# A change to a kernel

A Trainium2 kernel in raw Bass. Each change is traced through the code before it is run; then its result is given, and at the end why.

## The inputs

The reference program's inputs, by name, type and shape:

~~~text
L0_attn_x: float32 [4, 1024, 128]
L0_attn_qkv_w: float32 [128, 16, 192]
L0_attn_qkv_b: float32 [16, 192]
L0_attn_out_w: float32 [16, 64, 128]
L0_attn_out_b: float32 [128]
L0_ffn_w_gate: int32 [384, 128]
L0_ffn_w_up: int32 [384, 128]
L0_ffn_w_down: int32 [128, 384]
L1_attn_ln_w: float32 [128]
L1_attn_ln_b: float32 [128]
L1_attn_w_slow: float32 [128, 3088]
L1_attn_w_out: float32 [1024, 128]
L1_ffn_Wg: float32 [128, 8]
L1_ffn_W1: float32 [8, 128, 256]
L1_ffn_b1: float32 [8, 256]
L1_ffn_W2: float32 [8, 256, 128]
L1_ffn_b2: float32 [8, 128]
~~~

## The kernel

This version passes the check below. Parts that the changes do not touch are left out, as marked.

~~~python
from contextlib import ExitStack
import concourse.bass as bass
from concourse import mybir
F32 = mybir.dt.float32
F32R = mybir.dt.float32r
BF16 = mybir.dt.bfloat16
I32 = mybir.dt.int32
ALU = mybir.AluOpType
ACT = mybir.ActivationFunctionType
AX = mybir.AxisListType
P = 128
E = 128
B, S = 4, 1024
ROWS = S // P
H, D = 16, 64
PAIRS = H // 2
HID = 384
NHID = HID // P
X, XH, NXB = 8, 256, 2
TOP = 2
QG = 2
GB = ROWS // QG
# ... lines 23 to 27 left out
CREDIT = 1
SCORES = 2 * ROWS
FLIPS = GB + 2 * GB
def flips_before(qb):
    return qb if qb < GB else GB + 2 * (qb - GB)
def block_kernel(nc, x, qkv_w, qkv_b, out_w, out_b, w_gate, w_up, w_down, ln_w, ln_b, w_slow, w_out,
                 Wg, W1, b1, W2, b2, out):
    top = ExitStack()
    with top:
        def sem(name):
            return top.enter_context(nc.semaphore(name))
# ... lines 39 to 42 left out
        pair = [psum("pair0", [P, 1024]), psum("pair1", [P, 1024])]
# ... lines 44 to 46 left out
        x1 = sbuf("x1", [P, B, ROWS, E])
        ident = sbuf("ident", [P, P])
        columns = sbuf("columns", [P, COLUMNS])
        minus_half = sbuf("minus_half", [P, ROWS])
        eps = sbuf("eps", [P, ROWS])
        slow_sb = sbuf("slow_sb", [P, 3, H * D])
        beta_w = sbuf("beta_w", [P, H])
        wout_sb = sbuf("wout_sb", [P, PAIRS, E])
# ... lines 55 to 57 left out
        kept = pair, flip, accum, misc, x1, ident, columns, minus_half, eps
        late = slow_sb, beta_w, wout_sb, wg_sb, b2_sb, late_loaded
# ... lines 60 to 62 left out
def layer0(nc, sem, sbuf, kept, x, qkv_w, qkv_b, out_w, out_b, w_gate, w_up, w_down, ln_w, ln_b, w_slow, w_out, Wg, b1, b2, late):
    pair, flip, accum, misc, x1, ident, columns, minus_half, eps = kept
    slow_sb, beta_w, wout_sb, wg_sb, b2_sb, late_loaded = late
    bq8, bk = columns[:, 0:H], columns[:, H:2 * H]
    ctx = ExitStack()
    with ctx:
        def sb(name, shape, dt=F32):
            return sbuf(name, shape, dt, ctx)
# ... lines 71 to 75 left out
        outw_sb = sb("outw_sb", [P, PAIRS, E])
# ... lines 77 to 79 left out
        xn_all = sb("xn_all", [P, B, ROWS, E])
        xn = sb("xn", [P, ROWS, E])
        xnT = sb("xnT", [P, S])
        stats = sb("stats", [P, ROWS, 6])
        mv = sb("mv", [P, ROWS, 2])
        rstd = sb("rstd", [P, ROWS])
# ... lines 86 to 90 left out
        v_sb = sb("v_sb", [P, ROWS, 2 * D])
# ... lines 92 to 97 left out
        probs_T = sb("probs_T", [P, 2, ROWS, 512])
        att_T = sb("att_T", [P, PAIRS, S])
# ... lines 100 to 135 left out
        with nc.Block() as block:
            @block.sync
            def _(sp):
# ... lines 139 to 153 left out
                with sp.Fori(0, B) as b:
                    with sp.Fori(0, PAIRS) as n:
                        sp.wait_ge(v_made, b * PAIRS + n + CREDIT)
# ... lines 157 to 161 left out
            def _(pool):
# ... lines 163 to 186 left out
                pool.dma_start(wout_sb[:], w_out.rearrange("(n p) e -> p n e", p=P)).then_inc(late_loaded, 16)
                pool.dma_start(wg_sb[:], Wg).then_inc(late_loaded, 16)
                pool.dma_start(b2_sb[:], b2).then_inc(late_loaded, 16)
                with pool.Fori(0, B) as b:
# ... lines 191 to 193 left out
                    pool.tensor_tensor(xn[:], xn_all[:, bass.ds(b, 1), :, :].rearrange("p a r e -> p (a r) e"),
                                       zero[:].unsqueeze(1).broadcast_to([P, ROWS, E]), ALU.add).then_inc(xn_placed, 1)
                    pool.wait_ge(small_loaded, 32)
                    pool.tensor_tensor(x1[:, bass.ds(b, 1), :, :].rearrange("p a r e -> p (a r) e"),
                                       x1[:, bass.ds(b, 1), :, :].rearrange("p a r e -> p (a r) e"),
                                       outb_bc[:].unsqueeze(1).broadcast_to([P, ROWS, E]), ALU.add).then_inc(xob_ready, 1)
                    with pool.Fori(0, PAIRS) as n:
                        pool.wait_ge(pair_loaded, 80 * (b * PAIRS + n + 1))
# ... lines 202 to 205 left out
            def _(act):
# ... lines 207 to 209 left out
                def keep_part(it, n, h, c):
# ... lines 211 to 213 left out
                    act.activation((q_st, k_hi)[c][h][:], pair[h][:], ACT.Identity, bias=bias[:, bass.ds(2 * n + h, 1)]
                                   ).then_inc(hi_kept, 1)
                def softmax(it, qb, h):
                    i = 2 * qb + h
                    act.wait_ge(max_ready, it * SCORES + i + 1)
                    act.activation(probs[:, h, qb % 2, 0:P * (qb + 1)], pair[h][:, columns_of(qb)], ACT.Exp,
                                   bias=neg_max[:, i:i + 1], accum_out=row_sum[:, i:i + 1]).then_inc(probs_ready, 1)
                def keep_flip(it, qb, h):
# ... lines 222 to 225 left out
                    act.activation(probs_T[:, h, key0 + lo:key0 + qb + 1, at:at + P],
                                   flip[1][:, 0:P * (qb + 1 - lo)].rearrange("p (k q) -> p k q", q=P),
                                   ACT.Copy).then_inc(flip1_kept, 1)
                def keep_recip(it, g):
                    act.wait_ge(recip_flipped, it * QG + g + 1 + CREDIT)
                    act.wait_ge(att_kept, it * QG + g + CREDIT)
                    act.activation(recip_T[:], misc[:], ACT.Copy).then_inc(recipT_kept, 1)
# ... lines 233 to 236 left out
                def unit(it, n, more):
# ... lines 238 to 250 left out
                    for qb in range(5, ROWS - 1):
# ... lines 252 to 254 left out
                    for h in range(2):
                        if more:
                            keep_part(it + 1, n + 1, h, 0)
                        keep_flip(it, ROWS - 1, h)
# ... lines 259 to 264 left out
                with act.Fori(0, B) as b:
                    act.wait_ge(xn_flipped1, b + 1 + CREDIT)
                    act.activation(xnT[:, 512:1024], flip[1][:], ACT.Copy).then_inc(xnT_act, 1)
                    for c in range(2):
                        for h in range(2):
                            keep_part(b * PAIRS, 0, h, c)
                    for j in range(NHID):
                        act.wait_ge(gate_ready, b * NHID + j + 1)
                        act.wait_ge(hid_kept, b * NHID + j + CREDIT)
                        act.activation(act_gate[:], pair[0][:], ACT.Silu).then_inc(silu_ready, 1)
                    begin(b * PAIRS)
                    with act.Fori(0, PAIRS - 1) as n:
                        unit(b * PAIRS + n, n, True)
                    unit(b * PAIRS + PAIRS - 1, PAIRS - 1, False)
            @block.vector
            def _(dve):
# ... lines 281 to 286 left out
                with dve.Fori(0, B) as b:
                    dve.wait_ge(x_loaded, 16 * B)
                    rows = [x1[:, bass.ds(b, 1), r, :].rearrange("p a e -> p (a e)") for r in range(ROWS)]
                    for r in range(ROWS):
# ... lines 291 to 294 left out
                    for r in range(ROWS):
# ... lines 296 to 298 left out
                    for r in range(ROWS):
# ... lines 300 to 305 left out
                dve.tensor_copy(gate_T[:], pair[0][:, 0:HID]).then_inc(setup_copied, 1)
                dve.tensor_copy(up_T[:], pair[0][:, HID:2 * HID]).then_inc(setup_copied, 1)
                dve.tensor_copy(down_T[:], pair[1][:, 0:HID]).then_inc(setup_copied, 1)
                dve.tensor_copy(columns[:], pair[1][:, 512:512 + COLUMNS]).then_inc(setup_copied, 1)
# ... lines 310 to 313 left out
                def keep_rest(it, n, h, c):
# ... lines 315 to 317 left out
                    dve.scalar_tensor_tensor((q_st, k_lo)[c][h][rows, :], pair[h][rows, :], bias[rows, bass.ds(2 * n + h, 1)],
                                             (q_st, k_hi)[c][h][rows, :].bitcast(F32), ALU.add, ALU.subtract
                                             ).then_inc(lo_kept, 1)
                def maximum(it, qb, h):
                    i = 2 * qb + h
                    dve.wait_ge(scores_ready, it * SCORES + i + 1)
                    dve.tensor_reduce(out=neg_max[:, i:i + 1], in_=pair[h][:, columns_of(qb)], axis=AX.X,
# ... lines 325 to 352 left out
                def unit(it, n, more):
# ... lines 354 to 367 left out
                    for qb in range(5, ROWS - 1):
# ... lines 369 to 371 left out
                    for h in range(2):
                        if more:
                            keep_rest(it + 1, n + 1, h, 0)
                        keep_flip(it, ROWS - 1, h)
# ... lines 376 to 382 left out
                with dve.Fori(0, B) as b:
                    dve.wait_ge(xn_flipped0, b + 1)
                    dve.tensor_copy(xnT[:, 0:512], flip[0][:]).then_inc(xnT_dve, 1)
                    for c in range(2):
                        for h in range(2):
                            keep_rest(b * PAIRS, 0, h, c)
                    for j in range(NHID):
                        dve.wait_ge(silu_ready, b * NHID + j + 1)
                        dve.wait_ge(up_ready, b * NHID + j + 1)
                        dve.tensor_tensor(hid_T[:, j, :], pair[1][:], act_gate[:], ALU.mult).then_inc(hid_kept, 1)
                    begin(b * PAIRS, 0)
                    with dve.Fori(0, PAIRS - 1) as n:
                        unit(b * PAIRS + n, n, True)
                    unit(b * PAIRS + PAIRS - 1, PAIRS - 1, False)
# ... lines 397 to 402 left out
            def _(pe):
# ... lines 404 to 409 left out
                for w in range(2):
                    for j in range(NHID):
                        pe.transpose(pair[0][:, w * HID + j * P:w * HID + (j + 1) * P], raw_f[:, w, j * P:(j + 1) * P], ident[:])
                for j in range(NHID):
                    pe.transpose(pair[1][:, j * P:(j + 1) * P], raw_f[:, 2, j * P:(j + 1) * P], ident[:])
                pe.transpose(pair[1][:, 512:512 + COLUMNS], stage[:], ident[0:COLUMNS, 0:COLUMNS]).then_inc(setup_flipped, 1)
                pe.wait_ge(mask_made, 2)
                pe.wait_ge(setup_copied, 4)
                def project(it, h, c):
                    if c:
                        pe.wait_ge(lo_kept, 4 * it + h + 1)
                    for half in range(2):
                        last = pe.matmul(pair[h][:, 512 * half:512 * (half + 1)],
# ... lines 423 to 425 left out
                def project_values(it):
                    for r in range(ROWS):
# ... lines 428 to 430 left out
                def score(it, qb, h):
# ... lines 432 to 439 left out
                    for lo in range(0, L, 512):
                        w = max(2 * P, min(512, L - lo))
                        for k, part in enumerate((k_hi, k_lo)):
                            pe.matmul(pair[h][:, at + lo:at + lo + w], lhsT=q_st[h][:, P * qb:P * (qb + 1)],
                                      rhs=part[h][:, lo:lo + w], start=k == 0, stop=k == 1 and lo + 512 < L)
                    pe.matmul(pair[h][:, at + L - P:at + L], lhsT=ident_bf[:], rhs=mask[:], start=False, stop=True
                              ).then_inc(scores_ready, 1)
                def flip_probs(it, qb, h):
# ... lines 448 to 450 left out
                    for f, before, lo, hi in todo:
                        pe.wait_ge((flip0_kept, flip1_kept)[f], before)
# ... lines 453 to 463 left out
                def weigh(it, g):
                    done = it * FLIPS + flips_before(GB * (g + 1)) + CREDIT
                    pe.wait_ge(flip0_kept, done)
                    pe.wait_ge(flip1_kept, done)
# ... lines 468 to 480 left out
                def unit(it, more):
# ... lines 482 to 498 left out
                    for qb in range(5, ROWS - 1):
# ... lines 500 to 504 left out
                    for h in range(2):
                        if more:
                            pe.wait_ge(probs_ready, it * SCORES + 2 * (ROWS - 1) + h + 1 + CREDIT)
                            project(it + 1, h, 0)
                        flip_probs(it, ROWS - 1, h)
# ... lines 510 to 517 left out
                with pe.Fori(0, B) as b:
                    pe.wait_ge(xn_placed, b + 1)
                    pe.wait_ge(x1_kept, 2 * b + CREDIT)
                    for r in range(ROWS):
# ... lines 522 to 527 left out
                    pe.wait_ge(q_scaled, b * PAIRS + 1)
                    for c in range(2):
                        for h in range(2):
                            project(b * PAIRS, h, c)
                    for j in range(NHID):
                        for h, w_T in enumerate((gate_T, up_T)):
                            if j == 0:
                                pe.wait_ge(lo_kept, 4 * PAIRS * b + 2 + h + 1)
# ... lines 536 to 539 left out
                            for half in range(2):
                                last = pe.matmul(pair[h][:, 512 * half:512 * (half + 1)], lhsT=w_T[:, P * j:P * (j + 1)],
# ... lines 542 to 545 left out
                    begin(b * PAIRS)
                    with pe.Fori(0, PAIRS - 1) as n:
                        unit(b * PAIRS + n, True)
                    unit(b * PAIRS + PAIRS - 1, False)
                    pe.wait_ge(outw_loaded, 16)
                    pe.wait_ge(att_kept, (b + 1) * PAIRS * QG + CREDIT)
                    for r in range(ROWS):
                        dst = flip[r // GB][:, P * (r % GB):P * (r % GB + 1)]
                        for n2 in range(PAIRS):
                            pe.matmul(dst, lhsT=att_T[:, n2, P * r:P * (r + 1)], rhs=outw_sb[:, n2, :], start=n2 == 0, stop=False)
                        for j in range(NHID):
                            last = pe.matmul(dst, lhsT=hid_T[:, j, P * r:P * (r + 1)], rhs=down_T[:, P * j:P * (j + 1)],
                                             start=False, stop=j == NHID - 1)
                        if r % GB == GB - 1:
                            last.then_inc(branch_ready, 1)
def layer1(nc, sem, sbuf, kept, W1, W2, late, out):
    pair, flip, accum, misc, x1, ident, columns, minus_half, eps = kept
    slow_sb, beta_w, wout_sb, wg_sb, b2_sb, late_loaded = late
    b1_col, lnw_col, lnb_col = columns[:, 2 * H:2 * H + X * NXB], columns[:, COLUMNS - 2:COLUMNS - 1], columns[:, COLUMNS - 1:COLUMNS]
    HD = H * D
    PARTS = 3 * B
    XS = X // B
    PRODS = 2 * B - 1
    SUMS = B - 1
    STEPS = SUMS * (SUMS + 1) // 2 - SUMS
    HALVES = 2 * B
    ctx = ExitStack()
    with ctx:
        def sb(name, shape, dt=F32):
            return sbuf(name, shape, dt, ctx)
        w1_sb = sb("w1_sb", [P, X, XH])
        w2_sb = sb("w2_sb", [P, X, NXB, E])
        experts_loaded = sem("experts_loaded")
        stats1 = sb("stats1", [P, B, 6])
        mv_n, mv_h = sb("mv_n", [P, B, 2]), sb("mv_h", [P, B, 2])
        rstd_n, rstd_h = sb("rstd_n", [P, B]), sb("rstd_h", [P, B])
        nrm = sb("nrm", [P, B, E])
        hat = sb("hat", [P, B, E])
        nrm_T = sb("nrm_T", [P, B * P])
        h_T = sb("h_T", [P, B * P])
        small = sb("small", [P, B * (H + X)])
        sig = sb("sig", [P, 2, B * H])
        beta = sb("beta", [P, B, H])
        gate = sb("gate", [P, B, X])
        stat4 = sb("stat4", [P, 4, B])
        above = sb("above", [P, B, X, X])
        equal = sb("equal", [P, B, X, X])
        earlier = sb("earlier", [P, X, X])
        rank = sb("rank", [P, B, X])
        score = sb("score", [P, B, X])
        score_T = sb("score_T", [X, B * P])
        e_buf = sb("e_buf", [P, 2, HD])
# ... lines 598 to 603 stand in the diff
        kk = sb("kk", [P, B, H])
        qk = sb("qk", [P, B, H])
        U = sb("U", [P, B, B, H])
# ... lines 607 to 613 stand in the diff
        inv_step, varn_step = sem("inv_step"), sem("varn_step")
        varn_ready, rstdn_ready, varh_ready, rstdh_ready = sem("varn_ready"), sem("rstdn_ready"), sem("varh_ready"), sem("rstdh_ready")
        nrm_ready, hat_ready, resid_ready = sem("nrm_ready"), sem("hat_ready"), sem("resid_ready")
        nrm_flipped, hat_flipped, nrmT_kept, hT_kept = sem("nrm_flipped"), sem("hat_flipped"), sem("nrmT_kept"), sem("hT_kept")
        small_made, small_kept, beta_low, beta_exp = sem("small_made"), sem("small_kept"), sem("beta_low"), sem("beta_exp")
# ... lines 619 to 625 stand in the diff
        terms_ready, sum_step, sum_ready = sem("terms_ready"), sem("sum_step"), sem("sum_ready")
        out_flipped, outT_kept = sem("out_flipped"), sem("outT_kept")
        attn_ready, fin_ready, stored = sem("attn_ready"), sem("fin_ready"), sem("stored")
        out_v = out.rearrange("s (t p) e -> t p s e", p=P)
        def heads(ap):
            return ap.rearrange("p (h d) -> p h d", h=H)
        def rows_of(t):
            return x1[:, :, bass.ds(t, 1), :].rearrange("p s a e -> p s (a e)")
        def row_of(t, s):
            return x1[:, s, bass.ds(t, 1), :].rearrange("p a e -> p (a e)")
        def tiles(engine, body):
            body(0, True, False)
            with engine.Fori(1, ROWS - 1) as t:
                body(t, False, False)
            body(ROWS - 1, False, True)
        with nc.Block() as block:
            @block.sync
            def _(sp):
                sp.dma_start(w1_sb[:], W1.rearrange("x e h -> e x h")).then_inc(experts_loaded, 16)
                sp.dma_start(w2_sb[:], W2.rearrange("x (j p) e -> p x j e", p=P)).then_inc(experts_loaded, 16)
                with sp.Fori(0, ROWS) as t:
                    sp.wait_ge(fin_ready, t + 1)
                    sp.dma_start(out_v[t], rows_of(t)).then_inc(stored, 16)
                sp.wait_ge(stored, 16 * ROWS)
            @block.gpsimd
            def _(pool):
                pool.memset(earlier[:], 1.0).then_inc(earlier_step, 1)
                pool.wait_ge(earlier_step, 1)
                pool.affine_select(out=earlier[:], in_=earlier[:], compare_op=ALU.is_gt, fill=0.0, base=0,
                                   pattern=[[1, X], [-1, X]], channel_multiplier=0).then_inc(earlier_made, 1)
                def deviation(t, mv, rstd, ready, step, done):
                    pool.wait_ge(ready, t + 1)
                    pool.tensor_tensor(rstd[:], mv[:, :, 1], eps[:, 0:B], ALU.add).then_inc(varn_step, 1)
                    pool.wait_ge(varn_step, 2 * t + step)
                    pool.tensor_tensor(rstd[:], rstd[:], minus_half[:, 0:B], ALU.pow).then_inc(done, 1)
                def norm_deviation(t):
                    deviation(t, mv_n, rstd_n, varn_ready, 1, rstdn_ready)
                def hat_deviation(t):
# ... lines 664 to 668 left out
                def products(t, s, first):
                    dst = prod[s % 2]
                    pool.wait_ge(qk_kept, 2 * (B * t + s + 1))
                    if s >= 2 or not first:
                        pool.wait_ge(prod_used, B * t + s - 1)
                    if s:
                        pool.tensor_tensor(dst[:, 0:s, :], ks[:, 0:s, :],
                                           ks[:, s:s + 1, :].broadcast_to([P, s, HD]), ALU.mult).then_inc(prod_ready, 1)
                    pool.tensor_tensor(dst[:, s:2 * s + 1, :], ks[:, 0:s + 1, :],
                                       qs[:, s % 2:s % 2 + 1, :].broadcast_to([P, s + 1, HD]), ALU.mult).then_inc(prod_ready, 1)
# ... lines 679 to 694 left out
                    products(t, 1, first)
                    products(t, 2, first)
                    if not last:
                        hat_deviation(t + 1)
                    sums(t, 1)
                    products(t, 3, first)
                    if not last:
                        residual(t + 1)
                norm_deviation(0)
                hat_deviation(0)
                residual(0)
                tiles(pool, tile)
                sums(ROWS - 1, 2)
                sums(ROWS - 1, 3)
            @block.scalar
            def _(act):
                def begin(t):
                    act.wait_ge(nrm_flipped, t + 1)
                    act.activation(nrm_T[:], flip[0][:], ACT.Copy).then_inc(nrmT_kept, 1)
                    act.wait_ge(hat_flipped, t + 1)
                    act.activation(h_T[:], flip[1][:], ACT.Identity, bias=lnb_col, scale=lnw_col).then_inc(hT_kept, 1)
                    act.wait_ge(small_made, t + 1)
                    act.activation(small[:], flip[0][:, 0:B * (H + X)], ACT.Copy).then_inc(small_kept, 1)
                    act.wait_ge(small_kept, t + 1)
                    act.activation(sig[:, 0, :], small[:, 0:B * H], ACT.Relu, scale=-1.0).then_inc(beta_low, 1)
                    act.activation(sig[:, 1, :], small[:, 0:B * H], ACT.Abs).then_inc(beta_low, 1)
                    act.wait_ge(beta_low, 2 * t + 2)
                    act.activation(sig[:], sig[:], ACT.Exp, scale=-1.0).then_inc(beta_exp, 1)
                    act.wait_ge(logit_ready, t + 1)
                    act.activation(gate[:], gate[:], ACT.Exp).then_inc(gate_exp, 1)
                def exps(t, s, first):
                    for k in range(2):
                        act.wait_ge(part_ready, PARTS * t + 3 * s + k + 1)
                        if s or not first:
                            act.wait_ge(qk_kept, 2 * (B * t + s - 1) + k + 1)
                        act.activation(e_buf[:, k, :], pair[(3 * s + k) % 2][:], ACT.Relu, scale=-1.0).then_inc(low_ready, 1)
                        act.wait_ge(low_ready, 2 * (B * t + s) + k + 1)
# ... lines 732 to 740 stand in the diff
                        if e >= 2 or not first:
                            act.wait_ge(y_ready, X * t + e - 1)
                        act.activation(hid[:, e % 2, j, :], flip[j][:], ACT.Relu,
                                       bias=b1_col[:, NXB * e + j:NXB * e + j + 1]).then_inc(hid_kept, 1)
# ... lines 745 to 751 stand in the diff
                    if not first:
                        act.wait_ge(attn_ready, t)
                    act.activation(score_T[:], flip[1][0:X, :], ACT.Copy).then_inc(scoreT_kept, 1)
                def tile(t, first, last):
                    for s in range(B):
                        keep_values(t, s, first)
                        if s < B - 1:
                            exps(t, s + 1, first)
                        relus(t, XS * s + 1, first)
                        if s < B - 1:
                            relus(t, XS * (s + 1), first)
                        if s == 2:
                            keep_scores(t, first)
                        if s >= 2:
                            keep_out(t, s - 2)
                        elif not first:
                            keep_out(t - 1, s + 2)
                    if not last:
                        begin(t + 1)
                        exps(t + 1, 0, False)
                        relus(t + 1, 0, False)
                begin(0)
                exps(0, 0, True)
                relus(0, 0, True)
                tiles(act, tile)
                for r in range(2, B):
                    keep_out(ROWS - 1, r)
            @block.vector
# ... lines 780 to 792 stand in the diff
                        last = dve.bn_stats(stats1[:, s, :], src(s))
                    last.then_inc(norm_step, 1)
                    dve.wait_ge(norm_step, 2 * t + step)
                    dve.memset(eps[:, 0:B], EPS)
                    for s in range(B):
                        last = dve.bn_aggr(mv[:, s, :], stats1[:, s, :])
                    last.then_inc(ready, 1)
                def normalise(src, dst, mv, rstd, rstd_ready, done, t):
                    dve.wait_ge(rstd_ready, t + 1)
                    for s in range(B):
                        last = dve.tensor_scalar(dst[:, s, :], src(s), mv[:, s, 0:1], rstd[:, s:s + 1],
                                                 ALU.subtract, ALU.mult)
                    last.then_inc(done, 1)
                def norm_statistics(t):
                    statistics(lambda s: row_of(t, s), mv_n, 1, varn_ready, t)
                def norm(t):
                    normalise(lambda s: row_of(t, s), nrm, mv_n, rstd_n, rstdn_ready, nrm_ready, t)
                    dve.wait_ge(nrm_ready, t + 1)
                    statistics(lambda s: nrm[:, s, :], mv_h, 2, varh_ready, t)
# ... lines 812 to 818 stand in the diff
                    logits = small[:, B * H:B * (H + X)].rearrange("p (s x) -> p s x", s=B)
                    dve.wait_ge(small_kept, t + 1)
                    link(dve.tensor_reduce(out=mx, in_=logits, axis=AX.X, op=ALU.max))
                    dve.tensor_tensor(gate[:], logits, over(mx), ALU.subtract).then_inc(logit_ready, 1)
                    dve.wait_ge(beta_exp, t + 1)
                    link(dve.tensor_scalar(sig[:, 1, :], sig[:, 1, :], 1.0, None, ALU.add))
                    link(dve.reciprocal(sig[:, 1, :], sig[:, 1, :]))
                    link(dve.tensor_tensor(beta[:].rearrange("p s h -> p (s h)"), sig[:, 0, :], sig[:, 1, :], ALU.mult))
                    dve.wait_ge(gate_exp, t + 1)
                    link(dve.tensor_reduce(out=total, in_=gate[:], axis=AX.X, op=ALU.add))
                    link(dve.reciprocal(inv, total))
                    link(dve.tensor_tensor(gate[:], gate[:], over(inv), ALU.mult))
                    mine = gate[:].unsqueeze(3).broadcast_to([P, B, X, X])
                    other = gate[:].unsqueeze(2).broadcast_to([P, B, X, X])
                    dve.tensor_tensor(above[:], other, mine, ALU.is_gt)
                    link(dve.tensor_tensor(equal[:], other, mine, ALU.is_equal))
                    dve.wait_ge(earlier_made, 1)
                    link(dve.tensor_tensor(equal[:], equal[:], earlier[:].unsqueeze(1).broadcast_to([P, B, X, X]), ALU.mult))
                    link(dve.tensor_tensor(above[:], above[:], equal[:], ALU.add))
                    link(dve.tensor_reduce(out=rank[:], in_=above[:], axis=AX.X, op=ALU.add))
                    link(dve.scalar_tensor_tensor(rank[:], rank[:], float(TOP), gate[:], ALU.is_lt, ALU.mult))
                    link(dve.tensor_reduce(out=top_sum, in_=rank[:], axis=AX.X, op=ALU.add))
# ... lines 841 to 848 stand in the diff
                def invert(t, s):
                    base = 3 * (B * t + s)
                    dve.wait_ge(qk_kept, 2 * (B * t + s + 1))
                    dve.tensor_reduce(out=inv_qk[:, s, 0, :], in_=heads(qs[:, s % 2, :]), axis=AX.X, op=ALU.add)
                    dve.tensor_reduce(out=inv_qk[:, s, 1, :], in_=heads(ks[:, s, :]), axis=AX.X, op=ALU.add).then_inc(inv_step, 1)
                    dve.wait_ge(inv_step, base + 1)
                    dve.reciprocal(inv_qk[:, s, :, :], inv_qk[:, s, :, :]).then_inc(inv_step, 1)
                    dve.wait_ge(inv_step, base + 2)
                    dve.tensor_tensor(U[:, s, s, :], inv_qk[:, s, 1, :], beta[:, s, :], ALU.mult).then_inc(inv_step, 1)
                    dve.wait_ge(inv_step, base + 3)
                    dve.scalar_tensor_tensor(decay[:, s, :], inv_qk[:, s, 1, :], -1.0, U[:, s, s, :], ALU.mult, ALU.mult)
                def gather(t, e):
                    dve.wait_ge(y_ready, X * t + e + 1)
                    if e == 0:
                        dve.wait_ge(resid_ready, t + 1)
                    for s in range(B):
# ... lines 865 to 871 stand in the diff
                        dve.tensor_reduce(out=kk[:, 0:r, :], in_=src[:, 0:r, :].rearrange("p s (h d) -> p s h d", h=H),
# ... lines 873 to 878 stand in the diff
                                               kk[:, 0:r, :].unsqueeze(2).broadcast_to([P, r, r, H]), ALU.mult))
                        if r > 1:
                            link(dve.tensor_reduce(out=U[:, r, 0:r, :], in_=tmp[:, 0:r, 0:r, :].rearrange("p s u h -> p u h s"),
                                                   axis=AX.X, op=ALU.add))
                        link(dve.tensor_tensor(U[:, r, 0:r, :], U[:, r, 0:r, :] if r > 1 else tmp[:, 0, 0:1, :],
                                               decay[:, r:r + 1, :].broadcast_to([P, r, H]), ALU.mult))
                    n = r + 1
                    link(dve.tensor_tensor(tmp[:, 0:n, 0:n, :], U[:, 0:n, 0:n, :],
                                           qk[:, 0:n, :].unsqueeze(2).broadcast_to([P, n, n, H]), ALU.mult))
                    if r:
                        link(dve.tensor_reduce(out=M[:, 0:n, :], in_=tmp[:, 0:n, 0:n, :].rearrange("p s u h -> p u h s"),
                                               axis=AX.X, op=ALU.add))
                    link(dve.tensor_tensor(M[:, 0:n, :], M[:, 0:n, :] if r else tmp[:, 0, 0:1, :],
# ... lines 892 to 898 stand in the diff
                                      vs[:, 0:n, :].rearrange("p s (h d) -> p (s h) d", h=H),
                                      M[:, 0:n, :].rearrange("p s h -> p (s h)").unsqueeze(2).broadcast_to([P, n * H, D]),
                                      ALU.mult).then_inc(terms_ready, 1)
                def finish(t):
                    dve.wait_ge(y_kept, X * (t + 1))
                    dve.wait_ge(attn_ready, t + 1)
# ... lines 905 to 940 stand in the diff
            def _(pe):
                pe.wait_ge(late_loaded, 16 * 7)
                pe.wait_ge(experts_loaded, 32)
                def begin(t, very_first):
                    pe.wait_ge(nrm_ready, t + 1)
                    if not very_first:
                        pe.wait_ge(outT_kept, HALVES * (t - 1) + 3)
                    for s in range(B):
                        last = pe.transpose(flip[0][:, P * s:P * (s + 1)], nrm[:, s, :], ident[:])
                    last.then_inc(nrm_flipped, 1)
                    pe.wait_ge(hat_ready, t + 1)
                    if not very_first:
                        pe.wait_ge(outT_kept, HALVES * (t - 1) + 4)
                    for s in range(B):
                        last = pe.transpose(flip[1][:, P * s:P * (s + 1)], hat[:, s, :], ident[:])
                    last.then_inc(hat_flipped, 1)
                    pe.wait_ge(nrmT_kept, t + 1)
                    for s in range(B):
                        pe.matmul(flip[0][:, B * H + X * s:B * H + X * (s + 1)], lhsT=nrm_T[:, P * s:P * (s + 1)], rhs=wg_sb[:],
                                  start=True, stop=True)
                    pe.wait_ge(hT_kept, t + 1)
                    for s in range(B):
                        last = pe.matmul(flip[0][:, H * s:H * (s + 1)], lhsT=h_T[:, P * s:P * (s + 1)], rhs=beta_w[:],
                                         start=True, stop=True)
                    last.then_inc(small_made, 1)
                def project(t, s, c, first):
                    n = 3 * s + c
                    if c == 2:
                        pe.wait_ge(qk_kept, 2 * (B * t + s) + 1)
                    elif c == 1 and (s or not first):
                        pe.wait_ge(vs_kept, B * t + s)
                    elif c == 0 and (s or not first):
                        pe.wait_ge(qk_kept, 2 * (B * t + s))
                    for half in range(2):
                        last = pe.matmul(pair[n % 2][:, 512 * half:512 * (half + 1)], lhsT=h_T[:, P * s:P * (s + 1)],
                                         rhs=slow_sb[:, c, 512 * half:512 * (half + 1)], start=True, stop=True)
                    last.then_inc(part_ready, 1)
                def hidden(t, e, first):
                    for j in range(NXB):
                        if e == 0:
                            pe.wait_ge((small_kept, hT_kept)[j], t + 1)
                        elif e % XS and (e > 3 * XS or (e > XS and not first)):
                            pe.wait_ge(outT_kept, HALVES * t + 2 * (e // XS - 3) + j + 1)
# ... lines 984 to 986 left out
                                  stop=True).then_inc(hid_ready, 1)
                def expert(t, e, first):
                    pe.wait_ge(hid_kept, X * NXB * t + NXB * (e + 1))
                    if e or not first:
                        pe.wait_ge(y_kept, X * t + e)
                    for s in range(B):
                        for j in range(NXB):
                            last = pe.matmul(accum[:, P * s:P * (s + 1)], lhsT=hid[:, e % 2, j, P * s:P * (s + 1)],
                                             rhs=w2_sb[:, e, j, :], start=j == 0, stop=j == NXB - 1)
                    last.then_inc(y_ready, 1)
                def flip_scores(t):
                    pe.wait_ge(score_ready, t + 1)
                    pe.wait_ge(hid_kept, NXB * (X * t + 3 * XS + 1))
                    for s in range(B):
                        last = pe.transpose(flip[1][0:X, P * s:P * (s + 1)], score[:, s, :], ident[:])
                    last.then_inc(score_flipped, 1)
                def flip_out(t, r, now, slot):
                    if r:
                        pe.wait_ge(sum_ready, SUMS * t + r)
                    else:
                        pe.wait_ge(terms_ready, B * t + 1)
                    for j in range(2):
                        if now is None:
                            pe.wait_ge(outT_kept, HALVES * t + 2 * (r - 1) + j + 1)
                        elif r == 0 and j == 1:
                            pe.wait_ge(scoreT_kept, t + 1)
                        else:
                            pe.wait_ge(hid_kept, X * NXB * now + NXB * min(XS * (slot + 1), X - 1) + j + 1)
                        for n in range(PAIRS // 2):
                            at = P * (PAIRS // 2 * j + n)
                            last = pe.transpose(flip[j][:, P * n:P * (n + 1)], terms[r % 2][:, 0, at:at + P], ident[:])
                        last.then_inc(out_flipped, 1)
                def join(t, r, first):
                    if r == 0:
                        pe.wait_ge(scoreT_kept, t + 1)
                        if not first:
                            pe.wait_ge(fin_ready, t)
                    dst = misc[:, P * r:P * (r + 1)]
# ... lines 1025 to 1031 stand in the diff
                    for c in range(2):
                        project(t, 0, c, first)
                    hidden(t, 0, first)
                def tile(t, first, last):
                    for s in range(B):
                        project(t, s, 2, first)
                        if s < B - 1:
                            for c in range(2):
                                project(t, s + 1, c, first)
                        hidden(t, XS * s + 1, first)
                        expert(t, XS * s, first)
                        if s < B - 1:
                            hidden(t, XS * (s + 1), first)
                        if s == 2:
                            flip_scores(t)
                        if s >= 2:
                            flip_out(t, s - 2, t, s)
                        elif not first:
                            flip_out(t - 1, s + 2, t, s)
                        expert(t, XS * s + 1, first)
                        if s >= 2:
                            join(t, s - 2, first)
                        elif not first:
                            join(t - 1, s + 2, False)
                    if not last:
                        begin(t + 1, False)
                        start(t + 1, False)
                begin(0, True)
                start(0, True)
                tiles(pe, tile)
                for r in range(2, B):
                    flip_out(ROWS - 1, r, None, None)
                    join(ROWS - 1, r, False)
_INS = ['L0_attn_x', 'L0_attn_qkv_w', 'L0_attn_qkv_b', 'L0_attn_out_w', 'L0_attn_out_b', 'L0_ffn_w_gate', 'L0_ffn_w_up',
        'L0_ffn_w_down', 'L1_attn_ln_w', 'L1_attn_ln_b', 'L1_attn_w_slow', 'L1_attn_w_out', 'L1_ffn_Wg', 'L1_ffn_W1',
        'L1_ffn_b1', 'L1_ffn_W2', 'L1_ffn_b2']
def kernel(**inputs):
    import numpy as np
# ... lines 1070 to 1081 left out
~~~

## The check

Each version is built for the chip and then run in the instruction-level simulator with its race detector on. The run must end, and the outputs must be finite and agree with the reference within bounds. A version can fail by a data race, a semaphore race, a deadlock, NaN or inf, wrong values, a read of memory that it has not written, or a refusal by the build. The simulator fills memory that was never written with NaN and refuses most reads of bytes that still belong to an earlier tile.

## Change 1, to the kernel above

~~~diff
--- before.py
+++ after.py
@@ -598,6 +598,7 @@
         qs = sb("qs", [P, 2, HD])
         ks = sb("ks", [P, B, HD])
         vs = sb("vs", [P, B, HD])
+        v_next = sb("v_next", [P, HD])
         inv_qk = sb("inv_qk", [P, B, 2, H])
         decay = sb("decay", [P, B, H])
         prod = [sb("prod0", [P, 2 * B - 3, HD]), sb("prod1", [P, 2 * B - 1, HD])]
@@ -607,7 +608,7 @@
         tmp = sb("tmp", [P, B, B, H])
         M = sb("M", [P, B, H])
         terms = [sb("terms0", [P, B - 1, HD]), sb("terms1", [P, B, HD])]
-        outs_T = sb("outs_T", [P, 2, PAIRS, P])
+        outs_T = sb("outs_T", [P, PAIRS, P])
         hid = sb("hid", [P, 2, NXB, B * P])
         earlier_step, earlier_made = sem("earlier_step"), sem("earlier_made")
         u_cleared, norm_step, gate_step, row_step = sem("u_cleared"), sem("norm_step"), sem("gate_step"), sem("row_step")
@@ -619,7 +620,7 @@
         logit_ready, gate_exp = sem("logit_ready"), sem("gate_exp_l1")
         score_ready, score_flipped, scoreT_kept = sem("score_ready"), sem("score_flipped"), sem("scoreT_kept")
         part_ready, low_ready, e_ready = sem("part_ready"), sem("low_ready"), sem("e_ready")
-        qk_kept, vs_kept = sem("qk_kept"), sem("vs_kept")
+        qk_kept, vs_kept, v0_placed = sem("qk_kept"), sem("vs_kept"), sem("v0_placed")
         hid_ready, hid_kept = sem("hid_ready"), sem("hid_kept_l1")
         y_ready, y_kept = sem("y_ready"), sem("y_kept")
         prod_ready, prod_used = sem("prod_ready"), sem("prod_used")
@@ -732,9 +733,12 @@
                         act.activation(e_buf[:, k, :], e_buf[:, k, :], ACT.Exp, scale=-1.0).then_inc(e_ready, 1)
                 def keep_values(t, s, first):
                     act.wait_ge(part_ready, PARTS * t + 3 * s + 3)
-                    if not first:
+                    if s == 1 and not first:
                         act.wait_ge(terms_ready, B * t)
-                    act.activation(vs[:, s, :], pair[(3 * s + 2) % 2][:], ACT.Copy).then_inc(vs_kept, 1)
+                    act.activation(vs[:, s, :] if s else v_next[:], pair[(3 * s + 2) % 2][:], ACT.Copy).then_inc(vs_kept, 1)
+                    if s == 1:
+                        act.wait_ge(vs_kept, B * t + 1)
+                        act.activation(vs[:, 0, :], v_next[:], ACT.Copy).then_inc(v0_placed, 1)
                 def relus(t, e, first):
                     for j in range(NXB):
                         act.wait_ge(hid_ready, X * NXB * t + NXB * e + j + 1)
@@ -745,7 +749,7 @@
                 def keep_out(t, r):
                     for j in range(2):
                         act.wait_ge(out_flipped, HALVES * t + 2 * r + j + 1)
-                        act.activation(outs_T[:, r % 2, PAIRS // 2 * j:PAIRS // 2 * (j + 1), :].rearrange("p n q -> p (n q)"),
+                        act.activation(outs_T[:, PAIRS // 2 * j:PAIRS // 2 * (j + 1), :].rearrange("p n q -> p (n q)"),
                                        flip[j][:], ACT.Copy).then_inc(outT_kept, 1)
                 def keep_scores(t, first):
                     act.wait_ge(score_flipped, t + 1)
@@ -780,13 +784,13 @@
             def _(dve):
                 dve.memset(U[:], 0.0).then_inc(u_cleared, 1)
                 dve.wait_ge(u_cleared, 1)
-                def links(done, total, t):
+                def links(done, steps, t, total, before):
                     count = [0]
                     def link(op):
                         op.then_inc(done, 1)
                         count[0] += 1
-                        assert count[0] <= total
-                        dve.wait_ge(done, total * t + count[0])
+                        assert count[0] <= steps
+                        dve.wait_ge(done, total * t + before + count[0])
                     return link
                 def statistics(src, mv, step, ready, t):
                     for s in range(B):
@@ -812,7 +816,7 @@
                 def norm_of_norm(t):
                     normalise(lambda s: nrm[:, s, :], hat, mv_h, rstd_h, rstdh_ready, hat_ready, t)
                 def gates(t):
-                    link = links(gate_step, GATES, t)
+                    link = links(gate_step, GATES, t, GATES, 0)
                     mx, total, top_sum, inv = (stat4[:, k, :] for k in range(4))
                     def over(ap):
                         return ap.unsqueeze(2).broadcast_to([P, B, X])
@@ -841,8 +845,10 @@
                     link(dve.reciprocal(inv, top_sum))
                     dve.tensor_tensor(score[:], rank[:], over(inv), ALU.mult).then_inc(score_ready, 1)
                     dve.wait_ge(score_ready, t + 1)
-                def keep(t, s):
+                def keep(t, s, first):
                     for k, dst in enumerate((qs[:, s % 2, :], ks[:, s, :])):
+                        if s == 0 and k == 1 and not first:
+                            dve.wait_ge(prod_ready, PRODS * t)
                         dve.wait_ge(e_ready, 2 * (B * t + s) + k + 1)
                         dve.scalar_tensor_tensor(dst, pair[(3 * s + k) % 2][:], 0.0, e_buf[:, k, :],
                                                  ALU.max, ALU.add).then_inc(qk_kept, 1)
@@ -865,7 +871,7 @@
                         last = dve.scalar_tensor_tensor(row_of(t, s), accum[:, P * s:P * (s + 1)], score[:, s, e:e + 1],
                                                         row_of(t, s), ALU.mult, ALU.add)
                     last.then_inc(y_kept, 1)
-                def mixing(t, r, link):
+                def sum_products(t, r):
                     src = prod[r % 2]
                     dve.wait_ge(prod_ready, PRODS * t + 2 * r + 1)
                     if r:
@@ -873,6 +879,8 @@
                                           axis=AX.X, op=ALU.add)
                     dve.tensor_reduce(out=qk[:, 0:r + 1, :], in_=src[:, r:2 * r + 1, :].rearrange("p s (h d) -> p s h d", h=H),
                                       axis=AX.X, op=ALU.add).then_inc(prod_used, 1)
+                def mixing(t, r):
+                    link = links(row_step, LINKS[r], t, sum(LINKS), sum(LINKS[:r]))
                     dve.wait_ge(prod_used, B * t + r + 1)
                     if r:
                         link(dve.tensor_tensor(tmp[:, 0:r, 0:r, :], U[:, 0:r, 0:r, :],
@@ -892,7 +900,8 @@
                                            inv_qk[:, r, 0:1, :].broadcast_to([P, n, H]), ALU.mult))
                 def row(t, r, first):
                     n = r + 1
-                    dve.wait_ge(vs_kept, B * t + n)
+                    dve.wait_ge(v0_placed, t + 1)
+                    dve.wait_ge(vs_kept, B * t + max(n, 2))
                     if r >= 2 or not first:
                         dve.wait_ge(out_flipped, HALVES * t + 2 * (r - 1))
                     dve.tensor_tensor(terms[r % 2][:, 0:n, :].rearrange("p s (h d) -> p (s h) d", h=H),
@@ -905,36 +914,42 @@
                     dve.tensor_tensor(rows_of(t), misc[:].rearrange("p (s e) -> p s e", s=B), rows_of(t), ALU.add
                                       ).then_inc(fin_ready, 1)
                 def tile(t, first, last):
-                    link = links(row_step, ROW_LINKS, t)
-                    for s in range(B):
-                        keep(t, s)
-                        if s == 0 and not first:
-                            row(t - 1, B - 1, False)
+                    for s in range(B):
+                        keep(t, s, first)
                         if s:
                             gather(t, XS * s - 1)
+                        if s == 0 and not first:
+                            sum_products(t - 1, B - 1)
+                            gather(t, 0)
+                            mixing(t - 1, B - 1)
+                            row(t - 1, B - 1, False)
                         if s == 2 and not first:
                             finish(t - 1)
                         if s == 3 and not last:
                             norm_of_norm(t + 1)
                         invert(t, s)
-                        if s == 0 and not last:
+                        if s == 1 and not last:
                             norm_statistics(t + 1)
-                        gather(t, XS * s)
+                        if s:
+                            sum_products(t, s - 1)
+                        if s or first:
+                            gather(t, XS * s)
                         if s == 2 and not last:
                             norm(t + 1)
                         if s:
-                            mixing(t, s - 1, link)
+                            mixing(t, s - 1)
                             row(t, s - 1, first)
                     gather(t, X - 1)
                     if not last:
                         gates(t + 1)
-                    mixing(t, B - 1, link)
-                GATES, ROW_LINKS = 14, 19
+                GATES, LINKS = 14, (2, 5, 6, 6)
                 norm_statistics(0)
                 norm(0)
                 norm_of_norm(0)
                 gates(0)
                 tiles(dve, tile)
+                sum_products(ROWS - 1, B - 1)
+                mixing(ROWS - 1, B - 1)
                 row(ROWS - 1, B - 1, False)
                 finish(ROWS - 1)
             @block.tensor
@@ -1025,7 +1040,7 @@
                     pe.matmul(dst, lhsT=score_T[:, P * r:P * (r + 1)], rhs=b2_sb[:], start=True, stop=False)
                     pe.wait_ge(outT_kept, HALVES * t + 2 * (r + 1))
                     for n in range(PAIRS):
-                        last = pe.matmul(dst, lhsT=outs_T[:, r % 2, n, :], rhs=wout_sb[:, n, :], start=False, stop=n == PAIRS - 1)
+                        last = pe.matmul(dst, lhsT=outs_T[:, n, :], rhs=wout_sb[:, n, :], start=False, stop=n == PAIRS - 1)
                     if r == B - 1:
                         last.then_inc(attn_ready, 1)
                 def start(t, first):
~~~

### Trace

1. Hunks in order.
- Buffers: `v_next` [P, 1024] is added, and `outs_T` goes from [P, 2, 8, 128] to [P, 8, 128].
- Semaphore `v0_placed` is added.
- `keep_values`: the s = 0 values go to `v_next`, the `terms_ready` wait remains only at s = 1, and an Act copy into `vs[:, 0]` is added.
- `keep_out` and `join`: the slot index is dropped.
- `links`: takes steps, a total and an offset; `gates` is adapted.
- `keep`: a wait `prod_ready >= PRODS * t` before `ks[:, 0]`.
- `mixing` is split into `sum_products` and `mixing`.
- `row`: waits on `v0_placed` and on `vs_kept` with max(n, 2).
- Vector `tile`: the last row's mixing moves into the next tile, `gather(t, 0)` goes before it, `norm_statistics(t+1)` moves from s = 0 to s = 1, and the tail is extended.

2. Space and shapes. `v_next` adds 4096 bytes per partition; `outs_T` loses 8*128*4 = 4096. The net is zero. `outs_T[:, 0:4, :]` flattened is 512 wide, like `flip[j]`; `outs_T[:, n, :]` is a 128x128 stationary operand. The new Act copy is fp32, SBUF to SBUF, which is legal.

3. `outs_T` with one slot. Can `keep_out(t, 1)` overwrite what `join(t, 0)` still reads? `keep_out(t, 1)` waits for `out_flipped >= 8t+3`, raised by the last transpose of `flip_out(t, 1)`, j = 0. On PE, `join(t, 0)` is issued at s = 2, `flip_out(t, 1)` at s = 3. The Trainium skill's TensorE page states that matmuls start and complete in program order, and a transpose is a matmul there. So the increment implies the eight reads of `join(t, 0)` are done. Rows 2 and 3 follow at s = 0 and 1 of the next tile in the same order, and the tail loop alternates `flip_out`, `join`. In the other direction, `join` waits for `outT_kept >= 8t+2(r+1)`, both halves. Closed.

4. `v_next` and `vs`. At t = 1, s = 0, Act waits for `part_ready >= 15` and writes `v_next`, raising `vs_kept` to 5. Row 3 of tile 0 may still read `vs[:, 0:4]`, but that write does not touch it. At s = 1 Act waits for `terms_ready >= 4`, raised by `row(0, 3)`, then writes `vs[:, 1]`, waits for `vs_kept >= 5`, and copies to `vs[:, 0]`. The s = 0 write is older in Act's FIFO, so 5 implies it is complete. Slots 2 and 3 come after that same wait.
Could the next write of `v_next` pass its old reader? `keep_out(t, 0)` waits on `out_flipped`, which follows `row(t, 0)`, which waited for `v0_placed >= t+1`. The copy is therefore complete before the next tile. Closed.

5. Readers of `vs`. `row(0, 0)` waits for `v0_placed >= 1` and `vs_kept >= 2`; `row(0, 1)` for 2, `row(0, 3)` for 4; `row(6, 3)` for 28 and `v0_placed >= 7`. PE reuses a pair bank after `vs_kept`, still incremented by the instruction that reads the bank. The second copy reads only SBUF and does not touch that count.

6. `ks` and `qs`. Pool's products read `ks[:, 0:4]` and `qs[:, 1]` for row 3. Since the old final mixing left the end of the tile, does `keep(t, 0)` overwrite early? PRODS = 7 (1+2+2+2). The k = 1 write waits for 7t, all products of the previous tile. The k = 0 write goes to `qs[:, 0]`, last read on Pool by `products(t-1, 2)`; `sum_products(t-1, 2)` at s = 3 waited for 7(t-1)+5, both of those products. `qs[:, 1]` is rewritten at s = 1, after `sum_products(t-1, 3)` waited for 7t. Closed.

7. Link counts. r = 0: tmp, M, so 2. r = 1: tmp, U, tmp, reduce M, M, so 5. r = 2 and 3: one more reduce, so 6. The sum is 19, the offsets 0, 2, 7, 13. `mixing(t-1, 3)` ends at 19t, and `mixing(t, 0)` waits for 19t+1 and +2. Issue order is rows 0, 1, 2, 3 throughout, the tail included. `gates` keeps 14 and offset 0. Names `LINKS` and `GATES` are assigned before the first call.

8. State carried over the tile border. `mixing(t-1, 3)` reads `U`, `inv_qk[:, 3]`, `decay[:, 3]`, `kk` and `qk`. `invert(t, 0)` writes `U[:, 0, 0]`, `inv_qk[:, 0]` and `decay[:, 0]`, but stands after mixing and row. `gates(t)` replaces `beta` earlier, and mixing does not read `beta`. `decay[:, 3]` has no increment, yet many Vector instructions with waited increments, the 14 links of `gates` among them, separate it from its reader. `sum_products(t, 0)` rewrites `qk` at s = 1, after row 3's links are done. `M` is read by `row(t-1, 3)` before `mixing(t, 0)` writes it. Closed.

9. Product buffers. `products(t, 0)` waits for `prod_used >= 4t-1`, given by `sum_products(t-1, 2)`. `products(t, 1)` waits for 4t, given by `sum_products(t-1, 3)` at s = 0. `mixing` waits for `prod_used >= 4t+r+1`, its own reduces.

10. Can `gather(t, 0)` before `row(t-1, 3)` make a cycle? It needs `y_ready >= 8t+1`, from `expert(t, 0)`. PE first runs `project(t, 0, 2)`, `project(t, 1, 0)` (needs `keep(t, 0)`) and `project(t, 1, 1)` (needs `vs_kept >= 4t+1`). That s = 0 value copy no longer waits for `terms_ready`, so no edge returns to row 3. `expert(t, 0)` needs `y_kept >= 8t`, given by `gather(t-1, 7)`. `resid_ready >= t+1` comes from Pool's `residual(t)`, at the end of the earlier tile; its waits are left out. Gather order is 0 to 7: s = 0 gives 0, s = 1 gives 1 and 2, s = 3 gives 5 and 6, then 7.

11. Can Act's s = 1 wait or the wider `row(t, 0)` wait hang? `row(t-1, 3)` needs `out_flipped >= 8(t-1)+4`, already reached on PE in the previous tile. It then releases Act's s = 1. `row(t, 0)` needs `keep_values(t, 1)`, whose projection needs only the first half of `keep(t, 1)`. `gather(t, 2)` before it needs `expert(t, 2)`, behind `project(t, 2, 1)` and `vs_kept >= 4t+2`, which Act supplies. No cycle.

12. `norm_statistics(t+1)` now follows `gather(t, 1)`. That needs `expert(t, 1)`, behind `flip_out(t-1, 2)`, which needs Pool's `sums(t-1, 2)`. If Pool ran `norm_deviation(t+1)` before those sums, a cycle would close. That part of Pool's `tile` is left out, so the order is not settled. With those sums first there is no cycle; `flip_out(t-1, 3)` comes after `expert(t, 1)`. `norm_step` counts keep their order, as does `norm(t+1)` at s = 2. The `eps` memset follows the `rstdh_ready` wait of the previous `norm_of_norm`, so Pool's last read is finished.

13. Forecast. Every printed new access has an order. The riskiest is the single `outs_T`, closed by the transpose increment behind the previous join on PE. The late copy into `vs[:, 0]` is closed by `terms_ready` and `v0_placed`. The remaining risk is a deadlock through the unseen Pool order of step 12. No printed line shows a fault, so the forecast is a pass.

Verdict before the run: it passes the check (chance of passing: 84 in 100).

### Result

The version passed the check.

## Why change 1 passed

A near version failed with a data race:

~~~text
RaceCondition: Single-core race (core 0)
WRITE(ks) without proper synchronization with prior op READ(ks) which is Pool instruction #89, but this WRITE is only synchronized with Pool instructions through #88.
Prior Instruction I-2095 :  PL TensorTensor wait:S[prod_used]>=2 out=[dt.float32@prod1_set:[[7168, 128], [1, 3072]]] in=[dt.float32@ks_set:[[4096, 128], [1, 3072]], dt.float32@ks_set+3072:[[4096, 128], [0, 3], [1, 1024]]] op=AluOpType.mult  update:S[prod_ready]++1
[cut]
~~~

From that version to this one:

~~~diff
--- before.py
+++ after.py
@@ -846,6 +846,8 @@
                     dve.tensor_tensor(score[:], rank[:], over(inv), ALU.mult).then_inc(score_ready, 1)
                     dve.wait_ge(score_ready, t + 1)
-                def keep(t, s):
+                def keep(t, s, first):
                     for k, dst in enumerate((qs[:, s % 2, :], ks[:, s, :])):
+                        if s == 0 and k == 1 and not first:
+                            dve.wait_ge(prod_ready, PRODS * t)
                         dve.wait_ge(e_ready, 2 * (B * t + s) + k + 1)
                         dve.scalar_tensor_tensor(dst, pair[(3 * s + k) % 2][:], 0.0, e_buf[:, k, :],
@@ -914,5 +916,5 @@
                 def tile(t, first, last):
                     for s in range(B):
-                        keep(t, s)
+                        keep(t, s, first)
                         if s:
                             gather(t, XS * s - 1)
~~~

The weakest place is `keep(t, 0)`, whose k = 1 step writes `ks[:, 0]`. Before the change, `mixing(t, B - 1)` at the end of each tile waited for `prod_ready` 7t + 7, so all seven Pool products of that tile were done before the next `keep`. The change moves that wait into `sum_products(t - 1, B - 1)`, which comes after `keep(t, 0)`. What replaces it is `dve.wait_ge(prod_ready, PRODS * t)`, placed before the `ks` write.

The near version lacks exactly this wait. Its message names I-2095, a Pool read of `ks` with `wait:S[prod_used]>=2`. That fits `products(0, 3)` (4*0 + 3 - 1 = 2): 3072 elements are `ks[:, 0:3]`, multiplied by row 3 broadcast. The Vector write was ordered only through the Pool instruction before it. The message prints only `WRITE(ks)`; that it is `keep(1, 0)` is likely, and the two added lines fit.

At t = 1 the wait asks for 7, which also covers the second product of s = 3, reading `ks[:, 0:4]`. It closes no cycle: `products(t - 1, 3)` needs `keep(t - 1, 3)` and `prod_used` 4(t - 1) + 2, both given in the previous tile.

The rule, a write must wait for another engine's earlier read, comes from the message; the Trainium skill's overview likewise calls unsynchronised access a hazard.

On a chip. No chip run of this version is shown, and a pass in the simulator leaves that open.

The trace in hindsight. The forecast was right. Step 6 decided it: it asked whether `keep(t, 0)` overwrites early once the old final mixing is gone, and closed that with the 7t wait. Step 13 instead named the single `outs_T` as riskiest, though the near version shows `ks` was the access at stake. The recounts hold: 1 + 2 + 2 + 2 = 7 products, 2 + 5 + 6 + 6 = 19 links, 14 gate links, 28 for `row(6, 3)`.

Step 12 left Pool's order of `norm_deviation` and `sums` open, and step 10 the waits of `residual`; both rest on left-out lines. The pass settles that neither deadlocks in the simulator.

To carry over. When a consumer that waited on another engine's counter moves past the next iteration's first overwrite of that engine's inputs, check that each overwrite still comes after a wait, its own or an earlier one, that reaches the last read of those bytes in the previous iteration, and that this wait closes no cycle.
